# A change to a kernel

A Trainium2 kernel in raw Bass. Each change is traced through the code before it is run; then its result is given, and at the end why.

## The kernel

This version passes the check below. Parts that the changes do not touch are left out, as marked.

~~~python
from contextlib import ExitStack
import concourse.bass as bass
from concourse import mybir
ALU = mybir.AluOpType
ACT = mybir.ActivationFunctionType
AX = mybir.AxisListType
F32 = mybir.dt.float32
F16 = mybir.dt.float16
BF16 = mybir.dt.bfloat16
I32 = mybir.dt.int32
I16 = mybir.dt.int16
P = 128
VOCAB = 25000
EPS = 1e-5
H_SHIFT = 10
EXP_MASK = 0x7F800000
ONE = 1 << 23
BIAS = 127
ROW_MIN, ROW_MAX = 34, 104
NB = 4
E4M3_MAX = 448.0
def gated_experts_kernel(nc, x, ids, ctx_t, g_x, g_f, wf_t, out):
    T, D = x.shape
    E = ctx_t.shape[0]
    K = D // P
    TILES = T // P
    JOBS = TILES + E - 1
    C = ids.shape[1]
    PER = VOCAB // E
    assert ids.shape == (P, C) and P * C == T and D * 4 == 2048
    with ExitStack() as stack:
        def sb(name, shape, dt):
            return stack.enter_context(nc.sbuf_tensor(name, shape, dt))
        def psum(name, shape, dt):
            return stack.enter_context(nc.psum_tensor(name, shape, dt))
        def sem(name):
            return stack.enter_context(nc.semaphore(name))
# ... lines 38 to 42 left out
        ones_bf = sb("ones_bf", [P, P], BF16)
# ... lines 44 to 46 left out
        iota_q = sb("iota_q", [P, P], F16)
        iota_tile = sb("iota_tile", [P, C, TILES], F32)
        token_no = sb("token_no", [P, C], F32)
        iota_job = sb("iota_job", [P, JOBS], F32)
        iota_slot = sb("iota_slot", [P, JOBS], F32)
        minus_half = sb("minus_half", [P, 1], F32)
        ids_s = sb("ids_s", [P, C], I32)
        reach = sb("reach", [P, E + 1, C], F32)
        member = sb("member", [P, E, C], F32)
        scan_one = sb("scan_one", [P, E * C], F32)
        count = sb("count", [P, E * C], F32)
        row_cum = sb("row_cum", [P, E + 1], F16)
        place = sb("place", [P, E, C], F32)
        slot_f = sb("slot_f", [P, C], F32)
        slot_i = sb("slot_i", [P, C], I32)
        q_i = sb("q_i", [P, C], I32)
        q_f = sb("q_f", [P, C], F32)
        tile_i = sb("tile_i", [P, C], I32)
        tile_f = sb("tile_f", [P, C], F32)
        hit = sb("hit", [P, C, TILES], F32)
        pick = sb("pick", [P, C, TILES], F16)
        onehot = sb("onehot", [P, C, P], F16)
        token_of = sb("token_of", [P, TILES], I32)
        start = sb("start", [P, E], F32)
        start_i = sb("start_i", [P, E], I32)
        bound = sb("bound", [P, E], F32)
        job_e = sb("job_e", [P, JOBS], F32)
        job_slot = sb("job_slot", [P, JOBS], F32)
        slot_e = sb("slot_e", [P, JOBS], F32)
        mask = sb("mask", [P, JOBS], F32)
        job_expert_i = sb("job_expert_i", [1, JOBS], I32)
        job_tile_i = sb("job_tile_i", [1, JOBS], I32)
        g_s = sb("g_s", [P, 2], F32)
        tg = sb("tg", [P, 2], F32)
        row_sq = sb("row_sq", [P, E], F32)
        half_i = sb("half_i", [P, E], I32)
        half_f = sb("half_f", [P, E], F32)
        w_bits = sb("w_bits", [P, E, 4], I32)
        job_is = sb("job_is", [P, E, JOBS], F32)
        job_of = sb("job_of", [P, E, JOBS], F32)
        job_inv_a = sb("job_inv_a", [P, JOBS], F32)
        job_z_mul = sb("job_z_mul", [P, JOBS], F32)
        job_mul = sb("job_mul", [P, JOBS], F32)
        diag = sb("diag", [P, P], F32)
        wf_max = sb("wf_max", [P, 2], F32)
        wf_scale = sb("wf_scale", [P, 1], F32)
        wf_inv = sb("wf_inv", [P, 1], F32)
        rmax = sb("rmax", [P, TILES], F32)
        xmax = sb("xmax", [P, 2], F32)
# ... lines 96 to 102 left out
        w_lo = sb("w_lo", [P, E * K * D], F16)
# ... lines 104 to 139 left out
        n_ps = psum("n_ps", [P, 512], F32)
# ... lines 141 to 143 left out
        NQ = len(qT_ps)
# ... lines 145 to 147 left out
        ids_loaded, g_loaded, wf_loaded = sem("ids_loaded"), sem("g_loaded"), sem("wf_loaded")
# ... lines 149 to 151 left out
        pool_const, pool_fill = sem("pool_const"), sem("pool_fill")
        route = sem("route")
        sums_done, sort_done = sem("sums_done"), sem("sort_done")
        onehot_done = sem("onehot_done")
        tokens_ready, jobs_ready = sem("tokens_ready"), sem("jobs_ready")
        tanh_done = sem("tanh_done")
        squares_done, norms_done, norms_read = sem("squares_done"), sem("norms_done"), sem("norms_read")
        w_scales, job_scales = sem("w_scales"), sem("job_scales")
# ... lines 160 to 176 left out
        M_OFF = 64 - BIAS
        SCALES = [(-1, BIAS + 15 - M_OFF),
# ... lines 179 to 181 left out
        S_W, INV_A, Z_MUL, INV_Y = range(4)
        def w_scale(e, n):
            return w_bits[:, e, n:n + 1].bitcast(F32)
        def chunk(t, i, k):
            return t[:, bass.ds(i * D + k * P, P)]
        def block_of(t, i):
            return t[:, bass.ds(i * D, D)]
        def w_block(t, e, k):
            return t[:, bass.ds(e * (K * D) + k * D, D)]
        STORE_LAG = 4
        def on_pool(i):
            return i % 4 != 3
        block = stack.enter_context(nc.Block())
        @block.sync
        def _(sp):
            sp.dma_start(ids_s[:, :], ids).then_inc(ids_loaded, 16)
            for e in range(E):
                if e == 2:
                    sp.wait_ge(x_gathered[1], 16)
                sp.dma_start(w32[:, e * K * D:(e + 1) * K * D].rearrange("p (k f) -> p k f", k=K),
                             ctx_t[e].rearrange("(k p) f -> p k f", p=P)).then_inc(w_loaded[e], 16)
            sp.dma_start(wf[:, :].rearrange("p (k f) -> p k f", k=K),
                         wf_t.rearrange("(k p) f -> p k f", p=P)).then_inc(wf_loaded, 16)
        @block.gpsimd
        def _(pool):
            pool.memset(reach[:, 0, :], 1.0).then_inc(pool_fill, 1)
            pool.memset(reach[:, E, :], 0.0).then_inc(pool_fill, 1)
            pool.memset(scan_one[:, :], 1.0).then_inc(pool_fill, 1)
            pool.memset(row_cum[:, 0:1], 0.0).then_inc(pool_fill, 1)
            pool.memset(ident[:, :], 0.0).then_inc(pool_fill, 1)
            pool.memset(below[:, :], 1.0).then_inc(pool_fill, 1)
            pool.memset(above[:, :], 1.0).then_inc(pool_fill, 1)
            pool.memset(ones_h[:, :], 1.0).then_inc(pool_fill, 1)
            pool.wait_ge(pool_fill, 8)
            pool.affine_select(out=below[:, :], in_=below[:, :], compare_op=ALU.is_gt, fill=0.0, base=0,
                               pattern=[[1, P]], channel_multiplier=-1).then_inc(pool_const, 1)
            pool.affine_select(out=above[:, :], in_=above[:, :], compare_op=ALU.is_gt, fill=0.0, base=0,
                               pattern=[[-1, P]], channel_multiplier=1).then_inc(pool_const, 1)
            pool.iota(iota_q[:, :], [[1, P]], base=0, channel_multiplier=0,
                      allow_small_or_imprecise_dtypes=True).then_inc(pool_const, 1)
            pool.iota(token_no[:, :], [[1, C]], base=0, channel_multiplier=C,
                      allow_small_or_imprecise_dtypes=True).then_inc(pool_const, 1)
            pool.iota(iota_tile[:, :, :], [[0, C], [1, TILES]], base=0, channel_multiplier=0,
                      allow_small_or_imprecise_dtypes=True).then_inc(pool_const, 1)
            pool.iota(iota_job[:, :], [[1, JOBS]], base=0, channel_multiplier=0,
                      allow_small_or_imprecise_dtypes=True).then_inc(pool_const, 1)
            pool.iota(iota_slot[:, :], [[P, JOBS]], base=0, channel_multiplier=1,
                      allow_small_or_imprecise_dtypes=True).then_inc(pool_const, 1)
            pool.affine_select(out=ident[:, :], in_=ident[:, :], compare_op=ALU.not_equal, fill=1.0, base=0,
                               pattern=[[-1, P]], channel_multiplier=1).then_inc(pool_const, 1)
            pool.memset(minus_half[:, :], -0.5).then_inc(pool_const, 1)
            pool.memset(ones_bf[:, :], 1.0).then_inc(pool_const, 1)
            for n, (coef, off) in enumerate(SCALES):
                pool.memset(scale_coef[:, n:n + 1], float(coef))
                ins = pool.memset(scale_off[:, n:n + 1], float(off * ONE))
            ins.then_inc(pool_const, 1)
            pool.memset(ones_f[:, :], 1.0).then_inc(pool_const, 1)
            pool.wait_ge(pool_const, 12)
            pool.tensor_copy(ident_bf[:, :], ident[:, :]).then_inc(pool_const, 1)
            def gather(i):
                pool.indirect_dma_start(block_of(x1, i), None, x,
                                        bass.IndirectOffsetOnAxis(ap=token_of[:, i:i + 1], axis=0),
                                        bounds_check=T - 1).then_inc(x_gathered[i], 16)
            def rstd_first(i):
                pool.wait_ge(var1_done, i + 1)
                if not isinstance(i, int) or i > 0:
                    pool.wait_ge(h_done, i)
                    pool.wait_ge(nmr1_done, i)
                pool.tensor_tensor(rstd1[:, :], var1[:, :], minus_half[:, :], ALU.pow)\
                    .then_inc(rstd1_done, 1)
            def rstd_second(i):
                pool.wait_ge(var2_done, i + 1)
                if not isinstance(i, int) or i > 0:
                    pool.wait_ge(h2_done, i)
                    pool.wait_ge(nmr2_done, i)
                pool.tensor_tensor(rstd2[:, :], var2[:, :], minus_half[:, :], ALU.pow)\
                    .then_inc(rstd2_done, 1)
            def store_tile(i):
                pool.wait_ge(out_done, i + 1)
                pool.indirect_dma_start(out, bass.IndirectOffsetOnAxis(ap=token_of[:, i:i + 1], axis=0),
                                        block_of(x1, i), None, bounds_check=T - 1).then_inc(stored, 16)
            def job(j):
                if not isinstance(j, int) or j + 2 < TILES:
                    rstd_first(j + 2)
                if not isinstance(j, int) or j >= E:
                    rstd_second(j - E)
# ... lines 268 to 277 left out
            for j in range(TILES - 2, TILES + E):
# ... lines 279 to 281 left out
                if JOBS - 2 <= j < JOBS:
                    for k in range((j - JOBS + 2) * K // 2, (j - JOBS + 3) * K // 2):
                        cols = slice(k * D, (k + 1) * D)
                        pool.tensor_tensor(wf_v[:, cols], wf_v[:, cols], wf_m[:, cols], ALU.add).then_inc(wft_done, 1)
                        pool.wait_ge(wft_done, k + 1)
                        pool.tensor_tensor(wf_q[:, cols], wf_v[:, cols], wf_m[:, cols], ALU.subtract)\
# ... lines 288 to 298 left out
                store_tile(i)
            pool.wait_ge(stored, 16 * TILES)
        @block.tensor
        def _(pe):
            pe.wait_ge(pool_const, 2)
            pe.wait_ge(route, 4)
            pe.matmul(base_ps, above[:, :], row_cum[:, 0:E], start=True, stop=False)
            pe.matmul(base_ps, below[:, :], row_cum[:, 1:E + 1], start=False, stop=True).then_inc(sums_done, 1)
            pe.matmul(start_ps, ones_h[:, :], row_cum[:, :], start=True, stop=True).then_inc(sums_done, 1)
            for c in range(C):
                if c % 4 == 0:
                    pe.wait_ge(onehot_done, c + 4)
                mm = pe.matmul(sort_ps, onehot[:, c, :], pick[:, c, :], start=(c == 0), stop=(c == C - 1))
            mm.then_inc(sort_done, 1)
            def row_norms(e):
                if e == 0:
                    pe.wait_ge(pool_const, 10)
                else:
                    pe.wait_ge(norms_read, e)
                for k in range(K):
                    pe.wait_ge(squares_done, K * e + k + 1)
                    mm = pe.matmul(n_ps[:, :], ones_bf[:, :], w_block(w_lo, e, k).bitcast(BF16), start=(k == 0),
                                   stop=(k == K - 1))
                mm.then_inc(norms_done, 1)
            row_norms(0)
            row_norms(1)
            def transpose_h(i):
                pe.wait_ge(h_done, i + 1)
                for k in range(K):
                    mm = pe.transpose(hT_ps[:, k * P:(k + 1) * P], h[:, k * P:(k + 1) * P], ident[:, :])
                mm.then_inc(hT_done, 1)
            def product(ps, lhs_hi, lhs_lo, expert, lo_ready, first=None):
                for k in range(K):
                    if first is not None:
                        pe.wait_ge(w_hi_done, K * first + k + 1)
                    pe.matmul(ps, lhs_hi(k), w_block(w_hi, expert, k), start=(k == 0), stop=False)
                for k in range(K):
                    if first is not None:
                        pe.wait_ge(w_lo_done, K * first + k + 1)
                    pe.matmul(ps, lhs_hi(k), w_block(w_lo, expert, k), start=False, stop=False)
                lo_ready()
                for k in range(K):
                    mm = pe.matmul(ps, lhs_lo(k), w_block(w_hi, expert, k), start=False, stop=(k == K - 1))
                return mm
            def up(j, tile, expert):
                loading = not isinstance(j, int) or j < TILES
                if loading:
                    pe.wait_ge(hT_hi_done, j + 1)
                def lo_ready():
                    if loading:
                        pe.wait_ge(hT_lo_done, j + 1)
                product(a_ps[:, :], lambda k: chunk(hT_hi, tile, k), lambda k: chunk(hT_lo, tile, k), expert,
                        lo_ready, j if isinstance(j, int) and j < E else None).then_inc(a_done, 1)
            def down(j, expert):
                pe.wait_ge(zT_hi_done, j + 1)
                if not isinstance(j, int) or j > 0:
                    pe.wait_ge(x1_done, j)
                product(y_ps[:, :], lambda k: zT_hi[:, k * P:(k + 1) * P], lambda k: zT_lo[:, k * P:(k + 1) * P],
                        expert, lambda: pe.wait_ge(zT_lo_done, j + 1)).then_inc(y_done, 1)
            def transpose_z(j):
                pe.wait_ge(z_done, j + 1)
                for k in range(K):
                    mm = pe.transpose(zT_ps[:, k * P:(k + 1) * P], z[:, k * P:(k + 1) * P], ident[:, :])
                mm.then_inc(zT_done, 1)
            def expert_of(j):
                return pe.value_load(job_expert_i[0:1, bass.ds(j, 1)], min_val=0, max_val=E - 1)
            def tile_of(j):
                return pe.value_load(job_tile_i[0:1, bass.ds(j, 1)], min_val=0, max_val=TILES - 1)
            def job(j):
                tile, expert = tile_of(j), expert_of(j)
                up(j, tile, expert)
                if not isinstance(j, int) or j + 1 < TILES:
                    transpose_h(j + 1)
                if isinstance(j, int) and 2 <= j + 1 < E:
                    row_norms(j + 1)
                if not isinstance(j, int) or j > 0:
                    down(j - 1, expert_of(j - 1))
                transpose_z(j)
            transpose_h(0)
            pe.wait_ge(jobs_ready, 2)
            for j in range(E):
                job(j)
            with pe.Fori(E, TILES - 1) as j:
                job(j)
            for j in range(TILES - 1, JOBS):
                job(j)
                if j == TILES - 1:
                    pe.wait_ge(pool_const, 12)
                    pe.wait_ge(wf_step, 2)
                    pe.matmul(m_ps[:, 0:P], ones_f[:, :], diag[:, :], start=True, stop=True).then_inc(wf_max_done, 1)
            down(JOBS - 1, expert_of(JOBS - 1))
            pe.wait_ge(xm_step, 2)
            pe.matmul(m_ps[:, P:2 * P], ones_f[:, :], diag[:, :], start=True, stop=True).then_inc(xmax_done, 1)
            def transpose_q(i):
                pe.wait_ge(q8_done[i], 1)
                if i >= NQ:
                    pe.wait_ge(qT_copied, i - NQ + 1)
                for k in range(K):
                    mm = pe.transpose(qT_ps[i % NQ][:, k * P:(k + 1) * P], q8[:, i % NB, k * P:(k + 1) * P],
                                      ident_bf[:, :])
                mm.then_inc(qT_done, 1)
            pe.wait_ge(pool_const, 13)
            pe.wait_ge(wfq_done, K)
            transpose_q(0)
            for i in range(TILES):
# ... lines 404 to 407 left out
                    pe.wait_ge(y8_done, i - NB + 1)
                for k in range(K):
                    mm = pe.matmul(f_ps[i % NB][:, :], qT[:, i % NB, k * P:(k + 1) * P], wf_q[:, k * D:(k + 1) * D],
                                   start=(k == 0), stop=(k == K - 1))
                mm.then_inc(f_done, 1)
        @block.scalar
        def _(act):
            act.dma_start(g_s[:, 0:1], g_x.partition_broadcast(P)).then_inc(g_loaded, 16)
            act.dma_start(g_s[:, 1:2], g_f.partition_broadcast(P)).then_inc(g_loaded, 16)
            act.wait_ge(g_loaded, 32)
            act.activation(tg[:, :], g_s[:, :], ACT.Tanh).then_inc(tanh_done, 1)
            def hT_high(i):
                act.wait_ge(hT_done, i + 1)
                act.activation(block_of(hT_hi, i), hT_ps[:, :], ACT.Copy).then_inc(hT_hi_done, 1)
            def squares(e):
                act.wait_ge(w_loaded[e], 16)
                for k in range(K):
                    act.activation(w_block(w_lo, e, k).bitcast(BF16), w_block(w32, e, k), ACT.Square)\
                        .then_inc(squares_done, 1)
            def w_high(e):
                act.wait_ge(w_scales, e + 1)
                for k in range(K):
                    act.activation(w_block(w_hi, e, k), w_block(w32, e, k), ACT.Copy, scale=w_scale(e, S_W))\
                        .then_inc(w_hi_done, 1)
            def norm_first(i):
                act.wait_ge(nmr1_done, i + 1)
                if not isinstance(i, int) or i > 0:
                    act.wait_ge(hT_done, i)
                act.activation(h[:, :], block_of(x1, i), ACT.Identity, bias=nmr1[:, :], scale=rstd1[:, :])\
                    .then_inc(h_done, 1)
            def norm_second(i):
                act.wait_ge(nmr2_done, i + 1)
                act.activation(block_of(h2, i), block_of(x1, i), ACT.Identity, bias=nmr2[:, :], scale=rstd2[:, :])\
                    .then_inc(h2_done, 1)
            def silu(j):
                act.wait_ge(a_done, j + 1)
                if isinstance(j, int) and j < E:
                    act.wait_ge(job_scales, 3 * (j + 1))
                if not isinstance(j, int) or j > 0:
                    act.wait_ge(z_done, j)
                act.activation(sg[:, :], a_ps[:, :], ACT.Silu, scale=job_inv_a[:, bass.ds(j, 1)]).then_inc(silu_done, 1)
            def zT_high(j):
                act.wait_ge(zT_done, j + 1)
                if not isinstance(j, int) or j > 0:
                    act.wait_ge(y_done, j)
                act.activation(zT_hi[:, :], zT_ps[:, :], ACT.Copy).then_inc(zT_hi_done, 1)
            def job(j):
                fixed = isinstance(j, int)
                if not fixed or j < JOBS:
                    silu(j)
                if not fixed or j + 1 < TILES:
                    hT_high(j + 1)
                if not fixed or j > E:
                    norm_second(j - E - 1)
                if not fixed or j < JOBS:
                    zT_high(j)
                if not fixed or j + 2 < TILES:
                    norm_first(j + 2)
            squares(0)
            w_high(0)
            squares(1)
            norm_first(0)
            hT_high(0)
            w_high(1)
            norm_first(1)
            for j in range(E + 1):
                job(j)
                if j + 2 < E:
                    squares(j + 2)
                if 2 <= j + 1 < E:
                    w_high(j + 1)
                if j == E:
                    act.wait_ge(w_lo_done, K * E)
            with act.Fori(E + 1, TILES - 2) as j:
                job(j)
            for j in range(TILES - 2, TILES + E + 1):
                job(j)
                if j == TILES:
                    act.wait_ge(wf_scaled, 1)
                    act.activation(wf_v[:, :], wf[:, :], ACT.Copy, scale=wf_inv[:, :]).then_inc(wfv_done, 1)
            def scaled(i):
                if i >= NB:
                    act.wait_ge(vt_done, i - NB + 1)
                act.activation(v[:, i % NB, :], block_of(h2, i), ACT.Copy, scale=x_inv[:, :]).then_inc(v_done, 1)
            def copy_qT(i):
                act.wait_ge(qT_done, i + 1)
                if i >= NB:
                    act.wait_ge(f_done, i - NB + 1)
                act.activation(qT[:, i % NB, :], qT_ps[i % NQ][:, 0:D], ACT.Copy).then_inc(qT_copied, 1)
            def to_bf16(i):
                act.wait_ge(f_done, i + 1)
                if i >= NB:
                    act.wait_ge(out_done, i - NB + 1)
                act.activation(y8[:, i % NB, :], f_ps[i % NB][:, :], ACT.Copy, scale=out_scale[:, :])\
                    .then_inc(y8_done, 1)
            act.wait_ge(xm_step, 5)
            V_AHEAD, Y_BEHIND = 3, 1
# ... lines 505 to 514 left out
        def _(dve):
            step = [0]
            def routed(ins):
                step[0] += 1
                ins.then_inc(route, 1)
                dve.wait_ge(route, step[0])
            dve.wait_ge(ids_loaded, 16)
            dve.wait_ge(pool_fill, 4)
            for e in range(1, E):
                ins = dve.tensor_scalar(reach[:, e, :], ids_s[:, :], float(e * PER), None, ALU.is_ge)
            routed(ins)
            routed(dve.tensor_tensor(member[:, :, :], reach[:, 0:E, :], reach[:, 1:E + 1, :], ALU.subtract))
            routed(dve.tensor_tensor_scan(count[:, :], scan_one[:, :], member[:, :, :].rearrange("p e c -> p (e c)"),
                                          0.0, ALU.mult, ALU.add))
            routed(dve.tensor_copy(row_cum[:, 1:E + 1], count[:, C - 1:E * C:C]))
            dve.wait_ge(sums_done, 1)
            routed(dve.tensor_tensor(place[:, :, :], count[:, :].rearrange("p (e c) -> p e c", e=E),
                                     base_ps.unsqueeze(2).to_broadcast([P, E, C]), ALU.add))
            routed(dve.tensor_tensor(place[:, :, :], place[:, :, :], member[:, :, :], ALU.mult))
            routed(dve.tensor_reduce(slot_f[:, :], place[:, :, :].rearrange("p e c -> p c e"), AX.X, ALU.add))
            routed(dve.tensor_scalar(slot_i[:, :], slot_f[:, :], -1.0, None, ALU.add))
            dve.tensor_scalar(q_i[:, :], slot_i[:, :], P - 1, None, ALU.bitwise_and)
            routed(dve.tensor_scalar(tile_i[:, :], slot_i[:, :], P.bit_length() - 1, None, ALU.logical_shift_right))
            dve.tensor_copy(q_f[:, :], q_i[:, :])
            routed(dve.tensor_copy(tile_f[:, :], tile_i[:, :]))
            dve.wait_ge(pool_const, 5)
            routed(dve.tensor_tensor(hit[:, :, :], iota_tile[:, :, :],
                                     tile_f[:, :].unsqueeze(2).to_broadcast([P, C, TILES]), ALU.is_equal))
            dve.tensor_tensor(pick[:, :, :], hit[:, :, :], token_no[:, :].unsqueeze(2).to_broadcast([P, C, TILES]),
                              ALU.mult)
            for c in range(C):
                dve.tensor_scalar(onehot[:, c, :], iota_q[:, :], q_f[:, c:c + 1], None, ALU.is_equal)\
                    .then_inc(onehot_done, 1)
            dve.wait_ge(sort_done, 1)
            dve.tensor_copy(token_of[:, :], sort_ps).then_inc(tokens_ready, 1)
            def w_scaling(e):
                dve.wait_ge(norms_done, e + 1)
                dve.tensor_reduce(row_sq[:, e:e + 1], n_ps[:, :], AX.X, ALU.max).then_inc(norms_read, 1)
                dve.wait_ge(norms_read, e + 1)
                routed(dve.tensor_scalar(half_i[:, e:e + 1], row_sq[:, e:e + 1].bitcast(I32), 1, EXP_MASK,
                                         ALU.logical_shift_right, ALU.bitwise_and))
                routed(dve.tensor_scalar(half_f[:, e:e + 1], half_i[:, e:e + 1], float(ROW_MIN * ONE),
                                         float(ROW_MAX * ONE), ALU.max, ALU.min))
                if e == 0:
                    dve.wait_ge(pool_const, 11)
                dve.scalar_tensor_tensor(out=w_bits[:, e, :], in0=scale_coef[:, :], scalar=half_f[:, e:e + 1],
                                         in1=scale_off[:, :], op0=ALU.mult, op1=ALU.add).then_inc(w_scales, 1)
                dve.wait_ge(w_scales, e + 1)
            w_scaling(0)
            dve.wait_ge(sums_done, 2)
            dve.tensor_copy(start[:, :], start_ps[:, 0:E])
            routed(dve.tensor_copy(start_i[:, :], start_ps[:, 0:E]))
            routed(dve.tensor_scalar(start_i[:, :], start_i[:, :], P.bit_length() - 1, None, ALU.logical_shift_right))
            for e in range(1, E):
                ins = dve.tensor_scalar(bound[:, e:e + 1], start_i[:, e:e + 1], float(TILES - 1), float(e),
                                        ALU.min, ALU.add)
            routed(ins)
            dve.wait_ge(pool_const, 7)
            routed(dve.tensor_scalar(job_e[:, :], iota_job[:, :], bound[:, 1:2], None, ALU.is_ge))
            for e in range(2, E):
                routed(dve.scalar_tensor_tensor(out=job_e[:, :], in0=iota_job[:, :], scalar=bound[:, e:e + 1],
                                                in1=job_e[:, :], op0=ALU.is_ge, op1=ALU.add))
            dve.tensor_copy(job_expert_i[:, :], job_e[0:1, :]).then_inc(jobs_ready, 1)
            dve.tensor_tensor(job_tile_i[:, :], iota_job[0:1, :], job_e[0:1, :], ALU.subtract).then_inc(jobs_ready, 1)
            for e in range(E):
                ins = dve.tensor_scalar(job_is[:, e, :], job_e[:, :], float(e), None, ALU.is_equal)
            routed(ins)
            routed(dve.scalar_tensor_tensor(out=job_slot[:, :], in0=job_e[:, :], scalar=-float(P),
                                            in1=iota_slot[:, :], op0=ALU.mult, op1=ALU.add))
            routed(dve.tensor_scalar(slot_e[:, :], job_slot[:, :], start[:, 1:2], None, ALU.is_ge))
            for e in range(2, E):
                routed(dve.scalar_tensor_tensor(out=slot_e[:, :], in0=job_slot[:, :], scalar=start[:, e:e + 1],
                                                in1=slot_e[:, :], op0=ALU.is_ge, op1=ALU.add))
            routed(dve.tensor_tensor(mask[:, :], slot_e[:, :], job_e[:, :], ALU.is_equal))
            dve.wait_ge(tanh_done, 1)
            routed(dve.tensor_scalar(mask[:, :], mask[:, :], tg[:, 0:1], None, ALU.mult))
            routed(dve.tensor_tensor(job_of[:, :, :], job_is[:, :, :],
                                     mask[:, :].unsqueeze(1).to_broadcast([P, E, JOBS]), ALU.mult))
            def job_tables(e):
                for table, chosen, n in ((job_inv_a, job_is, INV_A), (job_z_mul, job_is, Z_MUL),
                                         (job_mul, job_of, INV_Y)):
                    if e == 0:
                        ins = dve.tensor_scalar(table[:, :], chosen[:, 0, :], w_scale(0, n), None, ALU.mult)
                    else:
                        ins = dve.scalar_tensor_tensor(out=table[:, e:], in0=chosen[:, e, e:], scalar=w_scale(e, n),
                                                       in1=table[:, e:], op0=ALU.mult, op1=ALU.add)
                    ins.then_inc(job_scales, 1)
            job_tables(0)
            def w_low(e):
                for k in range(K):
                    dve.wait_ge(w_hi_done, K * e + k + 1)
                    dve.scalar_tensor_tensor(out=w_block(w_lo, e, k), in0=w_block(w32, e, k), scalar=w_scale(e, S_W),
                                             in1=w_block(w_hi, e, k), op0=ALU.mult, op1=ALU.subtract)\
                        .then_inc(w_lo_done, 1)
            def stats_first(i):
                if isinstance(i, int):
                    dve.wait_ge(x_gathered[i], 16)
                dve.bn_stats(bn1[:, :], block_of(x1, i)).then_inc(bn1_done, 1)
                dve.wait_ge(bn1_done, i + 1)
                if not isinstance(i, int) or i > 0:
                    dve.wait_ge(nmr1_done, i)
            def var_first(i):
                dve.bn_aggr(mv1[:, :], bn1[:, :]).then_inc(mv1_done, 1)
                dve.wait_ge(mv1_done, i + 1)
                dve.tensor_scalar(var1[:, :], mv1[:, 1:2], EPS, 0.25 ** H_SHIFT, ALU.add, ALU.mult)\
                    .then_inc(var1_done, 1)
            def shift_first(i):
                dve.wait_ge(rstd1_done, i + 1)
                if not isinstance(i, int) or i > 0:
                    dve.wait_ge(h_done, i)
                dve.scalar_tensor_tensor(out=nmr1[:, :], in0=mv1[:, 0:1], scalar=-1.0, in1=rstd1[:, :],
                                         op0=ALU.mult, op1=ALU.mult).then_inc(nmr1_done, 1)
            def hT_low(i):
                dve.wait_ge(hT_hi_done, i + 1)
                dve.tensor_tensor(block_of(hT_lo, i), hT_ps[:, :], block_of(hT_hi, i), ALU.subtract)\
                    .then_inc(hT_lo_done, 1)
            def z_of(j):
                dve.wait_ge(silu_done, j + 1)
                if not isinstance(j, int) or j > 0:
                    dve.wait_ge(zT_done, j)
                dve.scalar_tensor_tensor(out=z[:, :], in0=a_ps[:, :], scalar=job_z_mul[:, bass.ds(j, 1)],
                                         in1=sg[:, :], op0=ALU.mult, op1=ALU.mult).then_inc(z_done, 1)
            def zT_low(j):
                dve.wait_ge(zT_hi_done, j + 1)
                dve.tensor_tensor(zT_lo[:, :], zT_ps[:, :], zT_hi[:, :], ALU.subtract).then_inc(zT_lo_done, 1)
            def add_y(j):
                tile = dve.value_load(job_tile_i[0:1, bass.ds(j, 1)], min_val=0, max_val=TILES - 1)
                dve.wait_ge(y_done, j + 1)
                if not isinstance(j, int) or j > 0:
                    dve.wait_ge(x1_done, j)
                dve.scalar_tensor_tensor(out=block_of(x1, tile), in0=y_ps[:, :], scalar=job_mul[:, bass.ds(j, 1)],
                                         in1=block_of(x1, tile), op0=ALU.mult, op1=ALU.add).then_inc(x1_done, 1)
            def stats_second(i):
                dve.wait_ge(x1_done, i + E)
                dve.bn_stats(bn2[:, :], block_of(x1, i)).then_inc(bn2_done, 1)
                dve.wait_ge(bn2_done, i + 1)
                if not isinstance(i, int) or i > 0:
                    dve.wait_ge(nmr2_done, i)
            def var_second(i):
                dve.bn_aggr(mv2[:, :], bn2[:, :]).then_inc(mv2_done, 1)
                dve.wait_ge(mv2_done, i + 1)
                dve.tensor_scalar(var2[:, :], mv2[:, 1:2], EPS, None, ALU.add).then_inc(var2_done, 1)
            def shift_second(i):
                dve.wait_ge(rstd2_done, i + 1)
                if not isinstance(i, int) or i > 0:
                    dve.wait_ge(h2_done, i)
                dve.scalar_tensor_tensor(out=nmr2[:, :], in0=mv2[:, 0:1], scalar=-1.0, in1=rstd2[:, :],
                                         op0=ALU.mult, op1=ALU.mult).then_inc(nmr2_done, 1)
            def max_second(i):
                dve.wait_ge(h2_done, i + 1)
                dve.tensor_reduce(rmax[:, bass.ds(i, 1)], block_of(h2, i), AX.X, ALU.max, apply_absolute_value=True)\
                    .then_inc(rmax_done, 1)
            def job(j):
                fixed = isinstance(j, int)
                if not fixed or j + 2 < TILES:
                    stats_first(j + 2)
                if not fixed or j < JOBS:
                    z_of(j)
                if not fixed or j + 2 < TILES:
                    var_first(j + 2)
                if not fixed or j + 1 < TILES:
                    hT_low(j + 1)
                if not fixed or j > E:
                    shift_second(j - E - 1)
                if not fixed or j > E + 1:
                    max_second(j - E - 2)
                if not fixed or 1 <= j <= JOBS:
                    add_y(j - 1)
                if not fixed or j + 2 < TILES:
                    shift_first(j + 2)
                if not fixed or E <= j < TILES + E:
                    stats_second(j - E)
                if not fixed or j < JOBS:
                    zT_low(j)
                if not fixed or E <= j < TILES + E:
                    var_second(j - E)
            stats_first(0)
            var_first(0)
            w_low(0)
            shift_first(0)
            stats_first(1)
            hT_low(0)
            var_first(1)
            shift_first(1)
            w_scaling(1)
            job_tables(1)
            w_low(1)
            for j in range(E + 2):
                job(j)
                if 2 <= j + 1 < E:
                    w_scaling(j + 1)
                    job_tables(j + 1)
                    w_low(j + 1)
            for i in range(E + 4, TILES):
                dve.wait_ge(x_gathered[i], 16)
            with dve.Fori(E + 2, TILES - 2) as j:
                job(j)
            for j in range(TILES - 2, TILES + E + 1):
                job(j)
                if j == TILES - 2:
                    dve.wait_ge(wf_loaded, 16)
                    dve.tensor_reduce(wf_max[:, 0:1], wf[:, :], AX.X, ALU.max, apply_absolute_value=True)\
                        .then_inc(wf_step, 1)
                    dve.wait_ge(wf_step, 1)
                    dve.tensor_scalar(diag[:, :], ident[:, :], wf_max[:, 0:1], None, ALU.mult).then_inc(wf_step, 1)
                if j == TILES - 1:
                    dve.wait_ge(wf_max_done, 1)
                    routed(dve.tensor_reduce(wf_max[:, 1:2], m_ps[:, 0:P], AX.X, ALU.max))
                    routed(dve.tensor_scalar(wf_scale[:, :], wf_max[:, 1:2], 1.0 / E4M3_MAX, 1e-12, ALU.mult, ALU.max))
                    dve.reciprocal(wf_inv[:, :], wf_scale[:, :]).then_inc(wf_scaled, 1)
# ... lines 725 to 734 left out
            dve.wait_ge(xm_step, 1)
            dve.tensor_scalar(diag[:, :], ident[:, :], xmax[:, 0:1], None, ALU.mult).then_inc(xm_step, 1)
            dve.wait_ge(xmax_done, 1)
            dve.tensor_reduce(xmax[:, 1:2], m_ps[:, P:2 * P], AX.X, ALU.max).then_inc(xm_step, 1)
            dve.wait_ge(xm_step, 3)
            routed(dve.tensor_scalar(x_scale[:, :], xmax[:, 1:2], 1.0 / E4M3_MAX, 1e-12, ALU.mult, ALU.max))
            dve.reciprocal(x_inv[:, :], x_scale[:, :]).then_inc(xm_step, 1)
            dve.tensor_tensor(out_scale[:, :], x_scale[:, :], wf_scale[:, :], ALU.mult).then_inc(xm_step, 1)
            def grid(i):
                b = i % NB
                dve.wait_ge(v_done, i + 1)
                dve.tensor_scalar(ve[:, b, :].bitcast(I16), v[:, b, :].bitcast(I16)[:, 1::2], EXP_MASK >> 16, None,
                                  ALU.bitwise_and).then_inc(ve_done, 1)
                dve.wait_ge(ve_done, i + 1)
                if i >= NB:
                    dve.wait_ge(q8_done[i - NB], 1)
                dve.tensor_scalar(vm[:, b, :], ve[:, b, :], 2.0 ** -6, 1.5 * 2.0 ** 20, ALU.max, ALU.mult)\
                    .then_inc(vm_done, 1)
            def shifted(i):
                b = i % NB
                dve.wait_ge(vm_done, i + 1)
                dve.tensor_tensor(vt[:, b, :], v[:, b, :], vm[:, b, :], ALU.add).then_inc(vt_done, 1)
            def rounded(i):
                b = i % NB
                dve.wait_ge(vt_done, i + 1)
                if i >= NB:
                    dve.wait_ge(qT_done, i - NB + 1)
                dve.tensor_tensor(q8[:, b, :], vt[:, b, :], vm[:, b, :], ALU.subtract).then_inc(q8_done[i], 1)
            def finish(i):
                dve.wait_ge(y8_done, i + 1)
                dve.scalar_tensor_tensor(out=block_of(x1, i), in0=y8[:, i % NB, :], scalar=tg[:, 1:2],
                                         in1=block_of(x1, i), op0=ALU.mult, op1=ALU.add).then_inc(out_done, 1)
            OUT_BEHIND = 3
            for i in range(TILES + OUT_BEHIND):
# ... lines 769 to 775 left out
def kernel(**inputs):
# ... lines 777 to 782 left out
    B, S, D = a["x"].shape
# ... lines 784 to 791 left out
    args = [nc.dram_tensor(n, v.shape, _mybir.dt.from_np(v.dtype), kind="ExternalInput").ap()
            for n, v in arrays.items()]
    args.append(nc.dram_tensor("out_0", (B * S, D), _mybir.dt.float32, kind="ExternalOutput").ap())
# ... lines 795 to 798 left out
~~~

## The check

Each version is built for the chip and then run in the instruction-level simulator with its race detector on. The run must end, and the outputs must be finite and agree with the reference within bounds. A version can fail by a data race, a semaphore race, a deadlock, NaN or inf, wrong values, a read of memory that it has not written, or a refusal by the build. The simulator fills memory that was never written with NaN and refuses most reads of bytes that still belong to an earlier tile. The race detector takes semaphore waits and drains, with what follows from them, as order. Queue order serves between TensorE's matmuls and transposes, except in the row-tile case below; on another engine it does not order a compute instruction's write after an earlier compute instruction's read, whatever the distance. It also counts as data races, when nothing orders them, two engines on one PSUM bank and 32-partition quadrant, reads included; two matmuls from different row tiles of one tiling mode into one bank and quadrant; and two Pool instructions in which different Q7 cores both read or both write the same 16 partitions, the cores being counted from each operand's start partition. A wait on an engine's compute instruction covers its earlier compute instructions. Most reads of SBUF or PSUM bytes last written under another tensor's name are refused, padding included.

## Change 1, to the kernel above

~~~diff
--- before.py
+++ after.py
@@ -60,7 +60,7 @@
         slot_f = sb("slot_f", [P, C], F32)
         slot_i = sb("slot_i", [P, C], I32)
         q_i = sb("q_i", [P, C], I32)
-        q_f = sb("q_f", [P, C], F32)
+        q_h = sb("q_h", [P, C], F16)
         tile_i = sb("tile_i", [P, C], I32)
         tile_f = sb("tile_f", [P, C], F32)
         hit = sb("hit", [P, C, TILES], F32)
@@ -83,6 +83,7 @@
         half_f = sb("half_f", [P, E], F32)
         w_bits = sb("w_bits", [P, E, 4], I32)
         job_is = sb("job_is", [P, E, JOBS], F32)
+        table_loaded = sb("table_loaded", [P, 1], F32)
         job_of = sb("job_of", [P, E, JOBS], F32)
         job_inv_a = sb("job_inv_a", [P, JOBS], F32)
         job_z_mul = sb("job_z_mul", [P, JOBS], F32)
@@ -305,23 +306,25 @@
             pe.matmul(base_ps, above[:, :], row_cum[:, 0:E], start=True, stop=False)
             pe.matmul(base_ps, below[:, :], row_cum[:, 1:E + 1], start=False, stop=True).then_inc(sums_done, 1)
             pe.matmul(start_ps, ones_h[:, :], row_cum[:, :], start=True, stop=True).then_inc(sums_done, 1)
+            def row_norms(e, k):
+                if k == 0 and e > 0:
+                    pe.wait_ge(norms_read, e)
+                pe.wait_ge(squares_done, K * e + k + 1)
+                mm = pe.matmul(n_ps[:, :], ones_bf[:, :], w_block(w_lo, e, k).bitcast(BF16), start=(k == 0),
+                               stop=(k == K - 1))
+                if k == K - 1:
+                    mm.then_inc(norms_done, 1)
+            pe.wait_ge(pool_const, 10)
             for c in range(C):
                 if c % 4 == 0:
                     pe.wait_ge(onehot_done, c + 4)
                 mm = pe.matmul(sort_ps, onehot[:, c, :], pick[:, c, :], start=(c == 0), stop=(c == C - 1))
-            mm.then_inc(sort_done, 1)
-            def row_norms(e):
-                if e == 0:
-                    pe.wait_ge(pool_const, 10)
-                else:
-                    pe.wait_ge(norms_read, e)
-                for k in range(K):
-                    pe.wait_ge(squares_done, K * e + k + 1)
-                    mm = pe.matmul(n_ps[:, :], ones_bf[:, :], w_block(w_lo, e, k).bitcast(BF16), start=(k == 0),
-                                   stop=(k == K - 1))
-                mm.then_inc(norms_done, 1)
-            row_norms(0)
-            row_norms(1)
+                if c == C - 1:
+                    mm.then_inc(sort_done, 1)
+                if c % 4 == 3:
+                    row_norms(0, c // 4)
+            for k in range(K):
+                row_norms(1, k)
             def transpose_h(i):
                 pe.wait_ge(h_done, i + 1)
                 for k in range(K):
@@ -369,8 +372,9 @@
                 up(j, tile, expert)
                 if not isinstance(j, int) or j + 1 < TILES:
                     transpose_h(j + 1)
-                if isinstance(j, int) and 2 <= j + 1 < E:
-                    row_norms(j + 1)
+                if isinstance(j, int) and j + 2 < E:
+                    for k in range(K):
+                        row_norms(j + 2, k)
                 if not isinstance(j, int) or j > 0:
                     down(j - 1, expert_of(j - 1))
                 transpose_z(j)
@@ -378,9 +382,10 @@
             pe.wait_ge(jobs_ready, 2)
             for j in range(E):
                 job(j)
-            with pe.Fori(E, TILES - 1) as j:
-                job(j)
-            for j in range(TILES - 1, JOBS):
+            with pe.Fori(E, TILES - 2, 2) as j:
+                job(j)
+                job(j + 1)
+            for j in range(TILES - 2, JOBS):
                 job(j)
                 if j == TILES - 1:
                     pe.wait_ge(pool_const, 12)
@@ -414,8 +419,8 @@
         def _(act):
             act.dma_start(g_s[:, 0:1], g_x.partition_broadcast(P)).then_inc(g_loaded, 16)
             act.dma_start(g_s[:, 1:2], g_f.partition_broadcast(P)).then_inc(g_loaded, 16)
-            act.wait_ge(g_loaded, 32)
-            act.activation(tg[:, :], g_s[:, :], ACT.Tanh).then_inc(tanh_done, 1)
+            act.wait_ge(pool_fill, 3)
+            act.activation(table_loaded[:, :], scan_one[:, 0:1], ACT.Silu)
             def hT_high(i):
                 act.wait_ge(hT_done, i + 1)
                 act.activation(block_of(hT_hi, i), hT_ps[:, :], ACT.Copy).then_inc(hT_hi_done, 1)
@@ -442,7 +447,7 @@
             def silu(j):
                 act.wait_ge(a_done, j + 1)
                 if isinstance(j, int) and j < E:
-                    act.wait_ge(job_scales, 3 * (j + 1))
+                    act.wait_ge(job_scales, 2 if j == 0 else 3 * (j + 1))
                 if not isinstance(j, int) or j > 0:
                     act.wait_ge(z_done, j)
                 act.activation(sg[:, :], a_ps[:, :], ACT.Silu, scale=job_inv_a[:, bass.ds(j, 1)]).then_inc(silu_done, 1)
@@ -457,6 +462,10 @@
                     silu(j)
                 if not fixed or j + 1 < TILES:
                     hT_high(j + 1)
+                if fixed and j + 2 < E:
+                    squares(j + 2)
+                if fixed and 2 <= j + 1 < E:
+                    w_high(j + 1)
                 if not fixed or j > E:
                     norm_second(j - E - 1)
                 if not fixed or j < JOBS:
@@ -464,18 +473,16 @@
                 if not fixed or j + 2 < TILES:
                     norm_first(j + 2)
             squares(0)
+            act.wait_ge(g_loaded, 32)
+            act.activation(tg[:, :], g_s[:, :], ACT.Tanh).then_inc(tanh_done, 1)
             w_high(0)
             squares(1)
             norm_first(0)
             hT_high(0)
+            norm_first(1)
             w_high(1)
-            norm_first(1)
             for j in range(E + 1):
                 job(j)
-                if j + 2 < E:
-                    squares(j + 2)
-                if 2 <= j + 1 < E:
-                    w_high(j + 1)
                 if j == E:
                     act.wait_ge(w_lo_done, K * E)
             with act.Fori(E + 1, TILES - 2) as j:
@@ -535,16 +542,17 @@
             routed(dve.tensor_scalar(slot_i[:, :], slot_f[:, :], -1.0, None, ALU.add))
             dve.tensor_scalar(q_i[:, :], slot_i[:, :], P - 1, None, ALU.bitwise_and)
             routed(dve.tensor_scalar(tile_i[:, :], slot_i[:, :], P.bit_length() - 1, None, ALU.logical_shift_right))
-            dve.tensor_copy(q_f[:, :], q_i[:, :])
+            dve.tensor_copy(q_h[:, :], q_i[:, :])
             routed(dve.tensor_copy(tile_f[:, :], tile_i[:, :]))
             dve.wait_ge(pool_const, 5)
             routed(dve.tensor_tensor(hit[:, :, :], iota_tile[:, :, :],
                                      tile_f[:, :].unsqueeze(2).to_broadcast([P, C, TILES]), ALU.is_equal))
             dve.tensor_tensor(pick[:, :, :], hit[:, :, :], token_no[:, :].unsqueeze(2).to_broadcast([P, C, TILES]),
                               ALU.mult)
-            for c in range(C):
-                dve.tensor_scalar(onehot[:, c, :], iota_q[:, :], q_f[:, c:c + 1], None, ALU.is_equal)\
-                    .then_inc(onehot_done, 1)
+            for c in range(0, C, 4):
+                dve.tensor_tensor(onehot[:, c:c + 4, :], iota_q[:, :].unsqueeze(1).to_broadcast([P, 4, P]),
+                                  q_h[:, c:c + 4].unsqueeze(2).to_broadcast([P, 4, P]), ALU.is_equal)\
+                    .then_inc(onehot_done, 4)
             dve.wait_ge(sort_done, 1)
             dve.tensor_copy(token_of[:, :], sort_ps).then_inc(tokens_ready, 1)
             def w_scaling(e):
@@ -560,7 +568,6 @@
                 dve.scalar_tensor_tensor(out=w_bits[:, e, :], in0=scale_coef[:, :], scalar=half_f[:, e:e + 1],
                                          in1=scale_off[:, :], op0=ALU.mult, op1=ALU.add).then_inc(w_scales, 1)
                 dve.wait_ge(w_scales, e + 1)
-            w_scaling(0)
             dve.wait_ge(sums_done, 2)
             dve.tensor_copy(start[:, :], start_ps[:, 0:E])
             routed(dve.tensor_copy(start_i[:, :], start_ps[:, 0:E]))
@@ -576,32 +583,24 @@
                                                 in1=job_e[:, :], op0=ALU.is_ge, op1=ALU.add))
             dve.tensor_copy(job_expert_i[:, :], job_e[0:1, :]).then_inc(jobs_ready, 1)
             dve.tensor_tensor(job_tile_i[:, :], iota_job[0:1, :], job_e[0:1, :], ALU.subtract).then_inc(jobs_ready, 1)
+            w_scaling(0)
             for e in range(E):
                 ins = dve.tensor_scalar(job_is[:, e, :], job_e[:, :], float(e), None, ALU.is_equal)
             routed(ins)
-            routed(dve.scalar_tensor_tensor(out=job_slot[:, :], in0=job_e[:, :], scalar=-float(P),
-                                            in1=iota_slot[:, :], op0=ALU.mult, op1=ALU.add))
-            routed(dve.tensor_scalar(slot_e[:, :], job_slot[:, :], start[:, 1:2], None, ALU.is_ge))
-            for e in range(2, E):
-                routed(dve.scalar_tensor_tensor(out=slot_e[:, :], in0=job_slot[:, :], scalar=start[:, e:e + 1],
-                                                in1=slot_e[:, :], op0=ALU.is_ge, op1=ALU.add))
-            routed(dve.tensor_tensor(mask[:, :], slot_e[:, :], job_e[:, :], ALU.is_equal))
-            dve.wait_ge(tanh_done, 1)
-            routed(dve.tensor_scalar(mask[:, :], mask[:, :], tg[:, 0:1], None, ALU.mult))
-            routed(dve.tensor_tensor(job_of[:, :, :], job_is[:, :, :],
-                                     mask[:, :].unsqueeze(1).to_broadcast([P, E, JOBS]), ALU.mult))
-            def job_tables(e):
-                for table, chosen, n in ((job_inv_a, job_is, INV_A), (job_z_mul, job_is, Z_MUL),
-                                         (job_mul, job_of, INV_Y)):
+            def job_tables(e, tables=((job_inv_a, job_is, INV_A), (job_z_mul, job_is, Z_MUL),
+                                      (job_mul, job_of, INV_Y))):
+                if e > 0:
+                    dve.wait_ge(job_scales, 3 * e)
+                for table, chosen, n in tables:
                     if e == 0:
                         ins = dve.tensor_scalar(table[:, :], chosen[:, 0, :], w_scale(0, n), None, ALU.mult)
                     else:
                         ins = dve.scalar_tensor_tensor(out=table[:, e:], in0=chosen[:, e, e:], scalar=w_scale(e, n),
                                                        in1=table[:, e:], op0=ALU.mult, op1=ALU.add)
                     ins.then_inc(job_scales, 1)
-            job_tables(0)
-            def w_low(e):
-                for k in range(K):
+            job_tables(0, ((job_inv_a, job_is, INV_A), (job_z_mul, job_is, Z_MUL)))
+            def w_low(e, k=None):
+                for k in (range(K) if k is None else [k]):
                     dve.wait_ge(w_hi_done, K * e + k + 1)
                     dve.scalar_tensor_tensor(out=w_block(w_lo, e, k), in0=w_block(w32, e, k), scalar=w_scale(e, S_W),
                                              in1=w_block(w_hi, e, k), op0=ALU.mult, op1=ALU.subtract)\
@@ -682,29 +681,47 @@
                     add_y(j - 1)
                 if not fixed or j + 2 < TILES:
                     shift_first(j + 2)
+                if fixed and j + 2 < E:
+                    w_scaling(j + 2)
+                    job_tables(j + 2)
+                if fixed and 2 <= j + 1 < E:
+                    w_low(j + 1)
                 if not fixed or E <= j < TILES + E:
                     stats_second(j - E)
                 if not fixed or j < JOBS:
                     zT_low(j)
                 if not fixed or E <= j < TILES + E:
                     var_second(j - E)
+            def masks():
+                routed(dve.scalar_tensor_tensor(out=job_slot[:, :], in0=job_e[:, :], scalar=-float(P),
+                                                in1=iota_slot[:, :], op0=ALU.mult, op1=ALU.add))
+                routed(dve.tensor_scalar(slot_e[:, :], job_slot[:, :], start[:, 1:2], None, ALU.is_ge))
+                for e in range(2, E):
+                    routed(dve.scalar_tensor_tensor(out=slot_e[:, :], in0=job_slot[:, :], scalar=start[:, e:e + 1],
+                                                    in1=slot_e[:, :], op0=ALU.is_ge, op1=ALU.add))
+                routed(dve.tensor_tensor(mask[:, :], slot_e[:, :], job_e[:, :], ALU.is_equal))
+                dve.wait_ge(tanh_done, 1)
+                routed(dve.tensor_scalar(mask[:, :], mask[:, :], tg[:, 0:1], None, ALU.mult))
+                routed(dve.tensor_tensor(job_of[:, :, :], job_is[:, :, :],
+                                         mask[:, :].unsqueeze(1).to_broadcast([P, E, JOBS]), ALU.mult))
+                job_tables(0, ((job_mul, job_of, INV_Y),))
+                job_tables(1)
+            w_low(0, 0)
             stats_first(0)
             var_first(0)
-            w_low(0)
+            w_low(0, 1)
             shift_first(0)
+            w_low(0, 2)
             stats_first(1)
+            w_low(0, 3)
+            var_first(1)
             hT_low(0)
-            var_first(1)
             shift_first(1)
             w_scaling(1)
-            job_tables(1)
+            masks()
             w_low(1)
             for j in range(E + 2):
                 job(j)
-                if 2 <= j + 1 < E:
-                    w_scaling(j + 1)
-                    job_tables(j + 1)
-                    w_low(j + 1)
             for i in range(E + 4, TILES):
                 dve.wait_ge(x_gathered[i], 16)
             with dve.Fori(E + 2, TILES - 2) as j:
~~~

### Trace

1. The diff, hunk by hunk.
   - `q_f` (F32) becomes `q_h` [P, C] F16, and `table_loaded` [P, 1] is new.
   - PE: `row_norms(e, k)` goes one matmul at a time into `n_ps`. Expert 0 is interleaved with the sort, and later experts run one job earlier.
   - PE `Fori` steps by 2 over two jobs; the tail starts at TILES - 2.
   - ACT: a dummy Silu reads `scan_one`, and Tanh follows `squares(0)`. `silu(0)` waits `job_scales` 2, `squares`/`w_high` move inside `job`, and `norm_first(1)` precedes `w_high(1)`.
   - DVE: `onehot` is built in four-column groups with `then_inc(onehot_done, 4)`, and `w_scaling(0)` comes later. `masks()` is split off, `job_tables` waits, `w_low(0, k)` is interleaved, and later experts' scaling moves inside `job`.

2. Shapes. D = 512, so K = 4, and `P * C == T` gives C = TILES. `pick` holds token numbers in F16, exact only to 2048, so the passing sort implies T <= 2048 and C <= 16. `row_norms(0, c // 4)` covers k = 0..3 exactly when C = 16; T itself is in left-out lines. A shorter C would never raise `norms_done`, but 16 matches the sizes (with E = 4, `w32` is 32 KiB, as is a 16-tile F32 block). The trace takes C = 16, E = 4.

3. Onehot. Values 0..127 are exact in F16. `q_h` is written by `tensor_copy`, and the following `routed(... tile_f ...)` waits, which covers it. Groups c = 0, 4, 8, 12 raise `onehot_done` to 4, 8, 12, 16; PE waits 4, 8, 12, 16. `pick` is earlier on DVE and is covered by the same wait. Both inputs are SBUF F16, starting at partition 0. Is an increment of 4 on a compute instruction legal? The Trainium skill's overview lists compute increments by 1. No printed line uses 4, so a small build risk stays open.

4. Interleaved accumulation. Could `n_ps` with `start=(k == 0)` clear `sort_ps`'s bits? The skill's PSUM page clears a whole 2 KiB bank. `n_ps` [P, 512] F32 fills one bank. The definition of `sort_ps` is left out. In the passing code `row_norms(0)` wrote all 512 columns with no wait on DVE's read of `sort_ps`, and `start_ps` was read only after `norms_done`; either one inside `n_ps` would have been overwritten. So both lie in other banks, and two open groups in different banks do not disturb each other.

5. Sort waiting on squares. PE after c = 3 waits `squares_done` 1, up to 4 after c = 15. ACT `squares(0)` needs `w_loaded[0]`, SP's second DMA with no wait before it. ACT first waits `pool_fill` 3, which is reach 0, reach E, then `scan_one`, so the dummy Silu reads written ones. Nothing reads or rewrites `table_loaded`. `pool_const` 10 on PE needs only Pool's own constants. SP's wait on `x_gathered[1]` before expert 2 does not precede expert 0 or 1, so no cycle forms.

6. Startup order. DVE: `w_scaling(0)` waits `norms_done` 1, then job_is, two tables (`job_scales` 2), `w_low(0, 0)` on `w_hi_done` 1. ACT: squares(0), Tanh, w_high(0), squares(1), norm_first(0), hT_high(0), norm_first(1), w_high(1). `norm_first(1)` needs `nmr1_done` 2 from `shift_first(1)`, which follows `hT_low(0)`, needing `hT_hi_done` 1 from the earlier `hT_high(0)`. `w_high(1)` needs `w_scales` 2 from `w_scaling(1)`, needing `norms_done` 2 from PE's `row_norms(1, k)`, whose squares(1) are already past. All waits are met. `var_first(1)` overwrites `mv1` only after `stats_first(1)` waited `nmr1_done` 1; `var1` is free because `shift_first(0)` waited `rstd1_done` 1.

7. Job tables. Is `job_z_mul` ordered for `z_of(0)`? It is the second increment; `silu(0)` waits 2 and `z_of` waits `silu_done` 1. `job_mul` is third, in `masks()`, after `tanh_done`. `job_tables(1)` waits 3 and raises 6; `job_tables(2)` waits 6. `silu(1)` waits 6, and `add_y(0)` follows `z_of(1)`, so `job_mul` column 0 is complete. `job_tables(1)` writes columns 1 on while `silu(0)` reads column 0: disjoint. `start` and `job_e` read in `masks()` were both followed by route waits, and `iota_slot` is the seventh `pool_const`, already awaited.

8. Job 0. PE: up(0), transpose_h(1), row_norms(2) with `norms_read` 2 and `squares_done` 9..12, transpose_z(0). ACT: silu(0), hT_high(1), squares(2), zT_high(0), norm_first(2). DVE: stats_first(2), z_of(0), var_first(2), hT_low(1), shift_first(2), w_scaling(2) on `norms_done` 3, job_tables(2), zT_low(0). transpose_z needs z_done 1, already given. No engine waits on something behind its own wait.

9. Job 1. ACT squares(3) follows hT_high(2), fed by transpose_h(2), which PE issues before row_norms(3). PE's down(0) comes next and releases DVE's add_y(0), which precedes w_scaling(3) on `norms_done` 4 and w_low(2) on `w_hi_done` 12. `w_high(2)` needs `w_scales` 3, given in DVE job 0. `silu(2)` needs 9, given. Job 2: w_high(3) has `w_scales` 4 from DVE job 1; w_low(3) brings `w_lo_done` to 16 for up(3). `w_low(e)` overwrites the squares only after `w_scaling(e)` saw `norms_done`, so PE's reads are finished.

10. PE loop. `Fori(4, 14, 2)` visits 4, 6, 8, 10, 12 with j and j + 1, hence jobs 4..13; the tail runs 14..18. At 14, transpose_h(15) is still issued. `expert_of(j - 1)` for the second job resolves to j. Offsets of the loop variable were already used in waits and loads. Tile and expert loads stay in bounds.

11. Bank sharing on reads: `n_ps` is read by DVE under `norms_done`, and the next `row_norms` waits `norms_read`. `start_ps` is read after `sort_done` while PE writes only `n_ps`, until transpose_h(0) waits on `h_done`, later than that read. Space changes by a few bytes.

12. Weighing: no cycle, race or stale read follows from printed lines. The riskiest new access is `z_of(0)` reading `job_z_mul` under the lowered wait; `act.wait_ge(job_scales, 2 ...)` followed by `silu_done` closes it. Residual doubt lies in the increment of 4 and the unseen T. The forecast is a pass.

Verdict before the run: it passes the check (chance of passing: 85 in 100).

### Result

The version passed the check.

## Why change 1 passed

A near version failed with a data race:

~~~text
RaceCondition: Single-core race (core 0)
READ(job_mul) without proper synchronization with prior op WRITE(job_mul) which is DVE instruction #67, but this READ is only synchronized with DVE instructions through #66.
Prior Instruction I-2866 : DVE TensorScalarPtr wait:S[route]>=29 out=[dt.float32@job_mul_set:[[19, 128], [1, 19]]] in=[dt.float32@job_of_set:[[76, 128], [1, 19]], dt.float32@w_bits_set+3:[[16, 128], [1, 1]]] op0=AluOpType.mult reverse0=False op1=AluOpType.bypass reverse1=False apply_transpose=False is_tensor_scalar_addr=False is_scalar_tensor_tensor=False is_tensor_tensor_scan=False negate_second_output=False  update:S[job_scales]++1
[cut]
~~~

From that version to this one:

~~~diff
--- before.py
+++ after.py
@@ -590,4 +590,6 @@
             def job_tables(e, tables=((job_inv_a, job_is, INV_A), (job_z_mul, job_is, Z_MUL),
                                       (job_mul, job_of, INV_Y))):
+                if e > 0:
+                    dve.wait_ge(job_scales, 3 * e)
                 for table, chosen, n in tables:
                     if e == 0:
~~~

The easiest break is on DVE, inside `masks()`. `job_tables(0, ((job_mul, job_of, INV_Y),))` writes `job_mul`, and `job_tables(1)` follows at once. Its third instruction reads `in1=table[:, e:]` of that same `job_mul`.

In the kernel before the change, `w_scaling(1)` stood between `job_tables(0)` and `job_tables(1)`. Its waits, such as `dve.wait_ge(w_scales, e + 1)`, covered the earlier DVE writes, as did those of the `stats_first` and `var_first` calls there. Change 1 puts all of these ahead of `masks()`, where `job_mul` is now first written, so that cover is gone.

The replacement is `if e > 0: dve.wait_ge(job_scales, 3 * e)`. For e = 1 it waits for 3: two increments from the first call and one from the `job_mul` write.

The near version lacks only these two lines. Its message names exactly that write, DVE #67 into `job_mul` from `job_of` with `job_scales++1`, and a read synchronized only through #66. The part of the message shown does not print the reader, but the code leaves only the `job_mul` instruction of `job_tables(1)`: the other readers, in later `job_tables` calls and `add_y`, come after further DVE waits such as the one on `bn1_done`.

The deciding rule comes from the check and its message: program order on DVE does not order this read after the write. The Trainium skill's VectorE page also says a same-engine read-after-write is not safe without a semaphore, yet it measured one intervening DVE op removing the stale read. Two stand between here, so harm on a chip is not shown.

The trace in hindsight. Step 7 decides it, with "`job_tables(1)` waits 3 and raises 6", but it records the wait without saying what it protects: the read of `job_mul` just after its write. Step 12 ranked `z_of(0)` reading `job_z_mul` as the riskiest access instead, so the central hazard was closed only in passing.

Step 2 inferred C = 16 and E = 4 because the sizes are not printed. The near message bears this out: rows of 19 and 76 give E = 4, and 19 = TILES + 3 gives 16 tiles. Step 4's bank placement rested on inference about left-out lines. The pass settles that the build accepts `then_inc(onehot_done, 4)`; it shows nothing about the chip.

To carry over. When a reordering brings a DVE write and a later DVE read-modify-write of the same table together, check whether any wait is left between them, and whether a new wait counts that last write.
